# A change to a kernel

A Trainium2 kernel in raw Bass. Each change is traced through the code before it is run; then its result is given, and at the end why.

## The inputs

From the reference program:

~~~python
kernel_name = 'mk_decoder_preln_d1_seqx_r8_9c7a1d'
~~~

The reference program's inputs, by name, type and shape:

~~~text
x: float32 [4, 512, 128]
ctx_768: float32 [4, 32, 96]
L0_attn_W_q: float32 [128, 128]
L0_attn_W_dkv: float32 [128, 32]
L0_attn_W_uk: float32 [32, 128]
L0_attn_W_uv: float32 [32, 128]
L0_attn_W_o: float32 [128, 128]
L0_attn_ln_gamma: float32 [32]
L0_attn_ln_beta: float32 [32]
L0_xattn_Wq: float32 [128, 512]
L0_xattn_Wk: float32 [96, 512]
L0_xattn_Wv: float32 [96, 512]
L0_xattn_Wo: float32 [512, 128]
L0_xattn_bo: float32 [128]
L0_ffn_w_gate: float32 [352, 128]
L0_ffn_w_up: float32 [352, 128]
L0_ffn_w_down: float32 [128, 352]
~~~

## The kernel

This version passes the check below. Parts that the changes do not touch are left out, as marked.

~~~python
import concourse.bass as bass
from concourse import mybir
from contextlib import ExitStack
B, S, DM = 4, 512, 128
P = 128
NT = S // P
H, HD = 16, 8
LAT = 32
NG, GH = 4, 4
XH, XD, XK, CW = 8, 64, 32, 96
XI = XH * XD
FF = 352
BLK = 16
FFB = FF // BLK
WALL = 3 * P + 3 * P + FF
R = 4
RX = R + 1
# ... lines 18 to 25 left out
SPLIT = 6 * HD
Q_PARTS = [(0, 3), (0, 2), (0, 1)]
K_PARTS = [(0, 0, 0), (1, 1), (2,)]
# ... lines 29 to 79 stand in the diff
                  L0_attn_ln_gamma, L0_attn_ln_beta, L0_xattn_Wq, L0_xattn_Wk, L0_xattn_Wv, L0_xattn_Wo,
                  L0_xattn_bo, L0_ffn_w_gate, L0_ffn_w_up, L0_ffn_w_down, rope_cos, rope_sin, out0):
    f32, bf16, i32 = mybir.dt.float32, mybir.dt.bfloat16, mybir.dt.int32
# ... lines 83 to 85 left out
    with ctx:
# ... lines 87 to 92 left out
        def carve(user, shape):
# ... lines 94 to 96 left out
            at = used[user]
            used[user] += size
            assert used[user] <= SPACE
            ap = space[0:shape[0], at:at + size]
# ... lines 101 to 120 left out
        bo = sb("bo", [P, DM])
# ... lines 122 to 152 left out
        xn = sb("xn", [P, NT, DM])
        xnT = sb("xnT", [P, S])
        lat = sb("lat", [P, NT, LAT])
# ... lines 156 to 159 left out
        latn = sb("latn", [P, NT, LAT])
        latT = sb("latT", [P, 2, S])
# ... lines 162 to 174 left out
        attT = late([P, R, P])
        x1 = late([P, R, DM])
        x1b = late([P, RX, DM])
        stats2 = sb("stats2", [P, R, 6])
        mv2 = sb("mv2", [P, R, 2])
        var2 = sb("var2", [P, R])
        rstd2 = sb("rstd2", [P, R])
        xn2 = late([P, R, DM])
        xn2T = late([P, R, P])
        xmax = sb("xmax", [P, R, XH])
        xsh = late([P, R, XH, XK])
        xexp = late([P, R, XH, XK])
        xden = sb("xden", [P, R, XH])
        xrden = sb("xrden", [P, R, XH])
        xprob = late([P, R, XH * XK])
        xprobT = late([P, R, 2 * P])
        x2 = late([P, RX, DM])
        stats3 = sb("stats3", [P, R, 6])
        mv3 = sb("mv3", [P, R, 2])
        var3 = sb("var3", [P, R])
        rstd3 = sb("rstd3", [P, R])
        xn3 = late([P, R, DM])
        scalex = sb("scalex", [P, R, DM // BLK])
        recipx = sb("recipx", [P, R, DM // BLK])
        normx = late([P, R, DM])
        expx = late([P, R, DM])
        dqx = late([P, R, DM])
        dqxT = late([P, R, P])
        tanh = late([P, R, FF])
        gated = late([P, R, FF])
        hid = late([P, R, FF])
        scaleh = sb("scaleh", [P, R, FFB])
        reciph = sb("reciph", [P, R, FFB])
        dqhT = late([P, R, 3 * P])
# ... lines 209 to 214 left out
        banks = misc + stp + mxp + [pvp]
        def bank_of(k, side):
            return side if k < LAST else 2 + k % NT
        names = """va_ready consts_ready ones_ready cross_ready zeros_ready attn_w_loaded ffn_w_loaded xattn_w_loaded
# ... lines 219 to 223 left out
            oTT_mm rsum_d att_d attT_mm attT_d o_mm x1_d stats2_d mv2_d var2_d rstd2_d xn2_d x1b_d xn2T_mm xn2T_d
            sim_mm xmax_d xsh_d xexp_d xden_d xrden_d xprob_d xprobT_mm xprobT_d xo_mm x2_d
            stats3_d mv3_d var3_d rstd3_d xn3_d maxx_d scalex_d recipx_d normx_d clampx_d expx_d sumx_d roundx_d dqx_d
# ... lines 227 to 231 left out
        def wait(eng, name, value):
            if not isinstance(value, int):
                eng.wait_ge(s[name], value)
                eng.nop(nofuse=True)
            elif value > 0:
                eng.wait_ge(s[name], value)
        def blocks(ap):
            return ap.rearrange("p (a c) -> p a c", c=BLK)
        def spread(ap, n):
            return ap.unsqueeze(2).to_broadcast([P, ap.shape[1], n])
        def rope_sum(eng, ops, b, side):
            n = 2 * b + side
            wait(eng, "turned_d", n + 1)
            ops.tensor_tensor(roped[:, side, :], turned[:, side, 0, :], turned[:, side, 1, :], ALU.add)\
# ... lines 246 to 254 left out
            ops.tensor_tensor(parts[:, side, 2, :], rest[:, side, :], parts[:, side, 1, :], ALU.subtract)\
                .then_inc(s["low_d"], 1)
# ... lines 257 to 270 stand in the diff
                sp.dma_start(xin[:, b, :, :], x[b].rearrange("(t p) n -> p t n", p=P)).then_inc(x_loaded[b], 16)
            def store_parts(b, side):
# ... lines 273 to 275 left out
                at = 0
                for n, lot in enumerate((Q_PARTS, K_PARTS)[side]):
                    width = 3 - n
                    dst = parts_dram[side, at:at + width].rearrange("a p n -> p a n")
# ... lines 280 to 284 left out
                    at += width
            def load_stacks(b, half):
                wait(sp, "st_mm", 6 * (NG * b - 2 + 2 * half))
# ... lines 288 to 296 left out
            def place_max(n):
                wait(sp, "nrows_d", n + 1)
                c = GH // 2 * (n % NG)
# ... lines 300 to 317 left out
            for at, src in ((0, L0_ffn_w_gate), (3 * P, L0_ffn_w_up)):
                sp.dma_start(wraw[:, at:at + 2 * P].rearrange("p (c k) -> p c k", c=2),
                             src[0:2 * P].rearrange("(c p) k -> p c k", p=P)).then_inc(s["ffn_w_loaded"], 16)
                sp.dma_start(wraw[0:FF - 2 * P, at + 2 * P:at + 3 * P], src[2 * P:FF]).then_inc(s["ffn_w_loaded"], 16)
# ... lines 322 to 328 left out
            for n in range(-1, NSLOT + 5):
                b, g = n // NG, n % NG
                for k in range(B * NT):
                    if n == min(k, LAST) + 8:
# ... lines 333 to 335 left out
                if in_range(n + 1):
# ... lines 337 to 344 left out
        def _(pool):
# ... lines 346 to 359 left out
            g.memset(latT[:, :, :], 0.0).then_inc(s["consts_ready"], 1)
            def rstd_of(mv, var, rstd, name, sl, n):
                wait(pool, "mv" + name, n + 1)
                g.tensor_scalar(var[:, sl], mv[:, sl, 1], EPS, None, ALU.add).then_inc(s["var" + name], 1)
                wait(pool, "var" + name, n + 1)
                g.tensor_tensor(rstd[:, sl], var[:, sl], halfneg[:, sl], ALU.pow).then_inc(s["rstd" + name], 1)
            def mask_probs(n, pair):
                wait(pool, "probs_d", 6 * n + 3 * pair + 3)
                for j in range(NT):
                    m = probs[n % 2][:, 2 * pair:2 * pair + 2, OFF[j]:OFF[j] + P]
# ... lines 370 to 412 stand in the diff
                if (g_, u) == WHEN[b]["rstd"]:
                    rstd_of(mv1, var1, rstd1, "1_d", slice(0, NT), b)
                if (g_, u) == WHEN[b]["lat_rstd"]:
                    rstd_of(mvl, varl, rstdl, "l_d", slice(0, NT), b)
                if (g_, u) == WHEN[b]["sum0"]:
                    rope_sum(pool, g, b, 0)
                if (g_, u) == WHEN[b]["rest0"]:
                    part_rest(pool, g, b, 0)
                if (g_, u) == WHEN[b]["sum1"]:
                    rope_sum(pool, g, b, 1)
                if (g_, u) == WHEN[b]["low0"]:
                    part_low(pool, g, b, 0)
                if (g_, u) == WHEN[b]["rest1"]:
                    part_rest(pool, g, b, 1)
                if (g_, u) == WHEN[b]["low1"]:
                    part_low(pool, g, b, 1)
            def weights():
                pool.wait_ge(s["w_recip"], 1)
                g.tensor_tensor(blocks(wnorm[:, :]), blocks(wraw[:, :]), spread(wrecip[:, :], BLK), ALU.mult)\
                    .then_inc(s["w_norm"], 1)
                finish_fp4(wnorm[:, :], wexp[:, :], wscale[:, :], wraw[:, :], "w_sum", "w_round", "w_dq", 0)
            project(0, *WHEN[0]["rstd"])
            project(0, *WHEN[0]["lat_rstd"])
            pool.wait_ge(s["latn_d"], 1)
# ... lines 437 to 453 stand in the diff
                return nc.scalar.activation(dst, src, ACT.Copy, scale=scale)
            for dst, src in ((gamma[:, :], L0_attn_ln_gamma.rearrange("(p a) -> p a", a=1)),
# ... lines 456 to 467 left out
            def project(b, g, u):
                if (g, u) == WHEN[b]["xnT"]:
                    act.wait_ge(s["xnT_mm"], b + 1)
                    copy(xnT[:, :], misc[0][:, :]).then_inc(s["xnT_d"], 1)
                if (g, u) == WHEN[b]["lat"]:
                    act.wait_ge(s["lat_mm"], b + 1)
                    wait(act, "latn_d", b)
                    copy(lat[:, :, :], misc[0][:, 0:NT * LAT].rearrange("p (t l) -> p t l", l=LAT))\
                        .then_inc(s["lat_d"], 1)
                if (g, u) == WHEN[b]["latT"]:
# ... lines 478 to 480 left out
                    nc.scalar.activation(latT[0:LAT, b % 2, :], misc[0][0:LAT, :], ACT.Identity, bias=beta[:, :],
                                         scale=gamma[:, :]).then_inc(s["latT_d"], 1)
                for side in range(2):
                    if (g, u) == WHEN[b][f"swap{side}"]:
                        act.wait_ge(s["cos_d"], 2 * b + side + 1)
                        wait(act, "low_d", 2 * b + side - 1)
                        copy(turned[0:P // 2, side, 1, :], banks[ROPE_BANK][P // 2:P, :])
                        copy(turned[P // 2:P, side, 1, :], banks[ROPE_BANK][0:P // 2, :]).then_inc(s["swapped_d"], 1)
                if (g, u) == WHEN[b]["high0"]:
                    high_part(b, 0)
                if (g, u) == WHEN[b]["mid0"]:
                    mid_part(b, 0)
                if (g, u) == WHEN[b]["high1"]:
                    high_part(b, 1)
                if (g, u) == WHEN[b]["mid1"]:
                    mid_part(b, 1)
            def values_in(b):
                act.wait_ge(s["v_mm"], b + 1)
                wait(act, "pv_mm", NG * b)
                copy(va[:, :, :, 0:HD], misc[0][:, :].rearrange("p (t h d) -> p t h d", t=NT, d=HD))\
                    .then_inc(s["va_d"], 1)
            def set_up(step):
                m = misc[(step + 1) % 2]
                act.wait_ge(s["set_mm"], step + 1)
                if step == 0:
                    copy(contextT[:, :], m[0:CW, 0:P]).then_inc(s["set_evac"], 1)
                elif step in (1, 2):
                    src = m[:, :].rearrange("p (c k) -> p c k", c=XI // P)
                    dst = (kx, vx)[step - 1]
                    copy(dst[0:XD, 0, :, :], src[0:XD])
                    copy(dst[XD:P, 1, :, :], src[XD:P]).then_inc(s["set_evac"], 1)
                elif step == 3:
                    copy(xwqT[:, :, :], m[:, :].rearrange("p (c k) -> p c k", c=XI // P)).then_inc(s["set_evac"], 1)
                elif step in (4, 5):
                    for i in range(4):
                        last = copy(wqk[:, :, 4 * (step - 4) + i, :],
                                    m[:, i * P:(i + 1) * P].rearrange("p (b k) -> p b k", k=XK), XSCALE)
                    last.then_inc(s["set_evac"], 1)
                elif step in (6, 7):
                    copy(vwo[:, step - 6, :, :], m[:, :].rearrange("p (b n) -> p b n", b=B)).then_inc(s["set_evac"], 1)
                elif step in (8, 9):
                    copy(wguT[:, step - 8, :], m[:, 0:FF]).then_inc(s["set_evac"], 1)
# ... lines 523 to 525 left out
            def exp_unit(n, u):
                act.wait_ge(s["st_mm"], 6 * n + u + 1)
                if u == 0:
                    wait(act, "pv_mm", n - 1)
                pair, k = u // 3, u % 3
                w = (512, 512, 256)[k]
                nc.scalar.activation(probs[n % 2][:, 2 * pair:2 * pair + 2, 512 * k:512 * k + w],
                                     st2[:, :].rearrange("p (h q) -> p h q", h=2)[:, :, 0:w], ACT.Exp, scale=SCALE)\
                    .then_inc(s["probs_d"], 1)
            def max_rows(n):
                act.wait_ge(s["nrows_mm"], n + 1)
                wait(act, "nrows_placed", 32 * n)
                copy(nrows[:, :], banks[MX_BANK + 2][0:2 * GH, 0:S // 2].bitcast(bf16)).then_inc(s["nrows_d"], 1)
            def values_out(n):
# ... lines 540 to 579 stand in the diff
                    copy(dqhT[0:FF - 2 * P, r, 2 * P:3 * P], banks[bank_of(k, 1)][0:FF - 2 * P, 2 * P:3 * P])\
                        .then_inc(s["dqhT_d"], 1)
# ... lines 582 to 587 left out
            for name in ("xnT", "lat", "swap0", "latT", "high0", "swap1", "mid0"):
                project(0, *WHEN[0][name])
            set_up(0)
            for name in ("high1", "mid1"):
                project(0, *WHEN[0][name])
            act.wait_ge(s["cross_ready"], 1)
            for step in range(1, EARLY):
                set_up(step)
# ... lines 596 to 611 stand in the diff
                        values_in(b)
                    if (n, u) in SET_UP:
                        set_up(EARLY + SET_UP.index((n, u)))
                    for m, _ in value_work(n, u, (4,)):
                        values_out(m)
        @block.vector
        def _(dve):
            v = nc.vector
            def row_stats(src, stats, mv, name, tiles, n, places=None):
                for t, at in zip(tiles, places or tiles):
                    last = v.bn_stats(stats[:, t, :], src[:, at, :])
                last.then_inc(s["stats" + name], 1)
                wait(dve, "stats" + name, n + 1)
                for t in tiles:
                    last = v.bn_aggr(mv[:, t, :], stats[:, t, :])
                last.then_inc(s["mv" + name], 1)
            def norm_rows(src, dst, mv, rstd, name, tiles, n, done, places=None):
                wait(dve, "rstd" + name, n + 1)
                for t, at in zip(tiles, places or tiles):
                    last = v.tensor_scalar(dst[:, t, :], src[:, at, :], mv[:, t, 0:1], rstd[:, t:t + 1],
                                           ALU.subtract, ALU.mult)
                last.then_inc(s[done], 1)
            def block_scale(src, scale, recip, max_name, scale_name, recip_name, n):
                v.tensor_reduce(scale, blocks(src), axis=AX.X, op=ALU.max, apply_absolute_value=True)\
                    .then_inc(s[max_name], 1)
                wait(dve, max_name, n + 1)
                v.tensor_scalar(scale, scale, 1.0 / 6.0, 1e-12, ALU.mult, ALU.max).then_inc(s[scale_name], 1)
                wait(dve, scale_name, n + 1)
                v.reciprocal(recip, scale).then_inc(s[recip_name], 1)
            def round_fp4(norm, expo, norm_name, exp_name, clamp_name, sum_name, n):
# ... lines 642 to 645 left out
                v.tensor_scalar(expo, expo, 1.0, ROUND, ALU.max, ALU.mult).then_inc(s[clamp_name], 1)
                wait(dve, clamp_name, n + 1)
                v.scalar_tensor_tensor(norm, norm, BIT_DOWN, expo, ALU.mult, ALU.add).then_inc(s[sum_name], 1)
            def turn_cos(b, side):
# ... lines 650 to 652 left out
                v.tensor_tensor(turned[:, side, 0, :], banks[ROPE_BANK][:, :], cos[:, :], ALU.mult)\
# ... lines 654 to 659 left out
            def project(b, g, u):
# ... lines 661 to 669 left out
                if (g, u) == WHEN[b]["latn"]:
                    wait(dve, "latT_mm", b)
                    norm_rows(lat, latn, mvl, rstdl, "l_d", range(NT), b, "latn_d")
# ... lines 673 to 686 left out
            def max_unit(n, m):
                dve.wait_ge(s["mx_mm"], 12 * n + m + 1)
                if m == 0:
                    wait(dve, "nlow_d", n)
                i, r, c, k = MAX_UNITS[m]
                w = P * (i + 1)
                wait(dve, "rmax_d", 12 * n + m - 1)
                for e in range(k):
                    last = v.tensor_tensor_reduce(out=summed[:, m % 2, e * w:(e + 1) * w],
                                                  in0=mxp[m % 3][:, e * w:(e + 1) * w], in1=causal[:, S - w:S],
                                                  scale=1.0, scalar=NEG, op0=ALU.add, op1=ALU.max,
                                                  accum_out=rmax[:, i, r, c + e:c + e + 1])
                last.then_inc(s["rmax_d"], 1)
            def max_parts(n):
                dve.wait_ge(s["rmax_d"], 12 * (n + 1))
                wait(dve, "nrows_mm", n)
                v.tensor_copy(nparts[:, :, :, 0, :], rmax[:, :, :, :]).then_inc(s["nhigh_d"], 1)
                dve.wait_ge(s["nhigh_d"], n + 1)
                v.tensor_tensor(nparts[:, :, :, 1, :], rmax[:, :, :, :], nparts[:, :, :, 0, :], ALU.subtract)\
                    .then_inc(s["nlow_d"], 1)
            def normalise(n):
                b, g = n // NG, n % NG
# ... lines 709 to 712 left out
                dve.wait_ge(s["rsum_d"], n + 1)
                wait(dve, "attT_mm", NT * (b - 1))
# ... lines 715 to 783 stand in the diff
                    v.tensor_tensor(outr[:, k % NT, :], banks[bank_of(k, 1)][:, 0:DM], x2[:, k % RX, :], ALU.add)\
                        .then_inc(s["outr_d"], 1)
            v.memset(ks[32:HALF, :, :].rearrange("p c n -> p (c n)").bitcast(f32), TWO_MINUS_ONES)                .then_inc(s["ones_ready"], 1)
            project(0, *WHEN[0]["stats"])
            project(0, *WHEN[0]["xn"])
# ... lines 789 to 793 left out
            for name in ("lat_stats", "turn0", "latn", "sin0"):
                project(0, *WHEN[0][name])
            rope_sum(dve, v, 0, 0)
            project(0, *WHEN[0]["turn1"])
            part_rest(dve, v, 0, 0)
            project(0, *WHEN[0]["sin1"])
# ... lines 800 to 802 left out
            part_low(dve, v, 0, 1)
            weights()
# ... lines 805 to 827 stand in the diff
            reader = [None, None] + 2 * [("probs_d", 6 * NSLOT)] + 4 * [None]
            def claim(bank, name, count):
# ... lines 830 to 832 left out
                return banks[bank]
            def project(b, g, u):
                if (g, u) == WHEN[b]["xnT"]:
                    pe.wait_ge(s["xn_d"], b + 1)
                    m = claim(0, "xnT_d", b + 1)
                    for t in range(NT):
                        last = tr(m[:, t * P:(t + 1) * P], xn[:, t, :], ident[:, :])
                    last.then_inc(s["xnT_mm"], 1)
                if (g, u) == WHEN[b]["lat"]:
                    pe.wait_ge(s["xnT_d"], b + 1)
                    m = claim(0, "lat_d", b + 1)
                    for t in range(NT):
                        last = mm(m[:, t * LAT:(t + 1) * LAT], xnT[:, t * P:(t + 1) * P], wdkv[:, :],
                                  start=True, stop=True)
                    last.then_inc(s["lat_mm"], 1)
                if (g, u) == WHEN[b]["latT"]:
                    pe.wait_ge(s["latn_d"], b + 1)
                    m = claim(0, "latT_d", b + 1)
                    for t in range(NT):
                        last = tr(m[0:LAT, t * P:(t + 1) * P], latn[:, t, :], ident[:, :])
                    last.then_inc(s["latT_mm"], 1)
                for side in range(2):
                    if (g, u) == WHEN[b][f"cos{side}"]:
# ... lines 856 to 858 left out
                        mm(m[:, :], (wq, wuk)[side][:, :], (xnT, latT[:, b % 2, :])[side][:, :], start=True, stop=True)\
                            .then_inc(s["rope_mm"], 1)
            def values_in(b):
                pe.wait_ge(s["latT_d"], b + 1)
                m = claim(0, "va_d", b + 1)
                for t in range(NT):
                    last = mm(m[:, t * P:(t + 1) * P], latT[:, b % 2, t * P:(t + 1) * P], wuv[:, :], start=True, stop=True)
                last.then_inc(s["v_mm"], 1)
            def set_up(step):
                if step == 0:
# ... lines 869 to 871 left out
                wait(pe, "set_evac", (0, 1, 1, 0, 4, 4, 3, 3, 0, 0, 0)[step])
# ... lines 873 to 894 left out
                elif step in (8, 9):
                    for c in range(3):
                        w = min(P, FF - c * P)
                        at = (3 * (step - 8) + c) * P
# ... lines 899 to 904 left out
            def max_pair(n, p):
                b, g = n // NG, n % NG
                if p == 0 and g in (0, 2):
                    pe.wait_ge(s["k_half" + str(g // 2)], 32 * (b + 1))
                    pe.wait_ge(s["q_half" + str(g // 2)], 32 * (b + 1))
                i, _, c0, k = MAX_UNITS[2 * p]
                w = P * (i + 1)
                units = [claim(MX_BANK + m % 3, "rmax_d", 12 * n + m + 1) for m in (2 * p, 2 * p + 1)]
                for e in range(k):
                    c = GH // 2 * g + c0 + e
                    for r in range(2):
                        rows = slice(HALF * r, HALF * r + SPLIT)
                        last = mm(units[r][:, e * w:(e + 1) * w], qs[rows, c, i * P:(i + 1) * P], ks[rows, c, 0:w],
                                  start=True, stop=True)
                        if e == k - 1:
                            last.then_inc(s["mx_mm"], 1)
            def max_rows(n):
                pe.wait_ge(s["nlow_d"], n + 1)
                m = claim(MX_BANK + 2, "nrows_d", n + 1)[0:2 * GH, 0:S // 2].bitcast(bf16)
                for t in range(NT):
                    last = tr(m[:, t * P:(t + 1) * P], nparts[:, t, :, :, :].rearrange("p r a h -> p (r a h)"),
                              identb[:, :])
                last.then_inc(s["nrows_mm"], 1)
            def score_unit(n, u):
                if u == 0:
                    pe.wait_ge(s["nrows_placed"], 32 * (n + 1))
                wait(pe, "probs_d", 6 * n + u)
                pair, k = u // 3, u % 3
                c = GH // 2 * (n % NG) + pair
                for j, at in (((0, 0),), ((1, 0), (3, 384)), ((2, 0),))[k]:
                    for r in range(2):
                        rows = slice(HALF * r, HALF * r + SPLIT + 2)
                        last = mm(stp[r][:, at:at + S - P * j], ks[rows, c, j * P:(j + 1) * P], qs[rows, c, j * P:S],
                                  start=True, stop=True)
                last.then_inc(s["st_mm"], 1)
            def values(n, j):
                if j == 0:
                    pe.wait_ge(s["masked_d"], 2 * (n + 1))
                    pe.wait_ge(s["va_d"], n // NG + 1)
                    claim(PV_BANK, "oT_d", n + 1)
                for i in range(GH):
                    last = mm(pvp[32 * i:32 * i + 32, j * P:S], va[:, j, GH * (n % NG) + i, :],
# ... lines 947 to 950 left out
            def values_turned(n):
                pe.wait_ge(s["oT_d"], n + 1)
                m = claim(PV_BANK, "att_d", n + 1)
# ... lines 954 to 1016 stand in the diff
                        w = min(P, FF - c * P)
                        last = mm(m[:, 0:DM], dqhT[0:w, k % R, c * P:(c + 1) * P], wdT[0:w, c, :],
                                  start=(c == 0), stop=(c == 2))
                    last.then_inc(s["down_mm"], 1)
            pe.wait_ge(s["consts_ready"], 2)
            project(0, *WHEN[0]["xnT"])
            pe.wait_ge(s["attn_w_loaded"], 16 * 9)
            project(0, *WHEN[0]["lat"])
            pe.wait_ge(s["w_sorted"], 1)
            for name in ("cos0", "latT", "cos1"):
                project(0, *WHEN[0][name])
            for step in range(EARLY):
                set_up(step)
            for p in range(6):
# ... lines 1031 to 1057 stand in the diff
                        else:
                            values_turned(m)
_INS = ['x', 'ctx_768', 'L0_attn_W_q', 'L0_attn_W_dkv', 'L0_attn_W_uk', 'L0_attn_W_uv', 'L0_attn_W_o',
# ... lines 1061 to 1086 left out
~~~

## The check

Each version is built for the chip and then run in the instruction-level simulator with its race detector on. The run must end, and the outputs must be finite and agree with the reference within bounds. A version can fail by a data race, a semaphore race, a deadlock, NaN or inf, wrong values, a read of memory that it has not written, or a refusal by the build. The simulator fills memory that was never written with NaN and refuses most reads of bytes that still belong to an earlier tile. The race detector takes semaphore waits and drains, with what follows from them, as order. Queue order serves between TensorE's matmuls and transposes, except in the row-tile case below; on another engine it does not order a compute instruction's write after an earlier compute instruction's read, whatever the distance. It also counts as data races, when nothing orders them, two engines on one PSUM bank and 32-partition quadrant, reads included; two matmuls from different row tiles of one tiling mode into one bank and quadrant; and two Pool instructions in which different Q7 cores both read or both write the same 16 partitions, the cores being counted from each operand's start partition. A wait on an engine's compute instruction covers its earlier compute instructions. Most reads of SBUF or PSUM bytes last written under another tensor's name are refused, padding included.

## Change 1, to the kernel above

~~~diff
--- before.py
+++ after.py
@@ -29,51 +29,59 @@
 OFF = [0, 512, 1024, 896]
 MX_BANK, PV_BANK = 4, 7
 NSLOT = B * NG
-STAGGER = 2
-LEAD = 6
 LAST = (B - 1) * NT
 SPACE = 2 * RX * P + R * (9 * P + 4 * XH * XK + 3 * FF + 3 * P)
-MAX_STEPS = [((0, 3),), ((0, 4),), ((0, 5), (0, 6)), ((0, 7), (0, 8)), ((0, 9),), ((0, 10), (0, 11)), (), ((1, 0),),
-             ((1, 1),), ((1, 2),)]
-PAIR_STEPS = [((0, 2),), (), ((0, 3),), ((0, 4),), ((0, 5),), (), (), ((1, 0),), ((1, 1),), ()]
-SCORE_STEPS = [0, 1, 3, 5, 6, 8]
-MASK_STEPS = [4, 9]
+STEPS = 20
+MAX_AT = [-26, -24, -22, -20, -18, -16, -16, -14, -14, -12, -10, -10]
+PAIR_AT = [-26, -24, -20, -16, -14, -12]
+SCORE_AT = [0, 2, 6, 10, 12, 16]
+MASK_AT = [8, 18]
+PARTS_AT, MAX_ROWS_AT = -8, -6
+VALUES_AT = [30, 34, 36, 38, 38, 40, 42]
+LAST_VALUES_AT = {NSLOT - 2: [24, 28, 30, 34, 36, 38, 38], NSLOT - 1: [20, 22, 24, 26, 26, 28, 28]}
+ROW = {"attT": 4, "attT_out": 4, "o": 8, "x1": 8, "rstd2": 10, "x1b": 10, "xn2": 14, "xn2T": 18, "xn2T_out": 18,
+       "sim": 22, "xmax": 22, "xsub": 22, "xexp": 24, "xden": 26, "xprob": 28, "xprobT": 30, "xprobT_out": 30, "xo": 34,
+       "x2": 34, "rstd3": 34, "xn3": 38, "scalex": 38, "normx": 38, "roundx": 40, "finishx": 40, "dqxT": 46,
+       "dqxT_out": 46, "gate": 48, "tanh": 48, "gated": 50, "up": 52, "hid": 52, "scaleh": 52, "normh": 54,
+       "roundh": 56, "finishh": 58, "dqhT": 62, "dqhT_out": 62, "down": 64, "out": 64}
+LAST_ROW = ROW
+ROW_AT = [STEPS * (k + 5) for k in range(LAST)] + [STEPS * (LAST + 5) - 12 + 4 * k for k in range(NT)]
+RANK_AT = dict(ROW)
+RANK = {name: i for i, name in enumerate(ROW)}
 HALF = 64
 TWO_MINUS_ONES = -(1.0 + 0xBF80 * 2.0 ** -23)
-MAX_PARTS, MAX_ROWS = 6, 7
 WHEN = {}
-WHEN[1] = {"stats": (0, 0), "rstd": (0, 0), "xn": (0, 2), "xnT": (0, 3), "lat": (0, 4), "lat_stats": (0, 6),
-           "lat_rstd": (0, 6), "latn": (0, 8), "latT": (0, 9),
-           "cos0": (0, 5), "turn0": (0, 7), "swap0": (0, 8), "sin0": (0, 9), "sum0": (1, 0), "high0": (1, 1),
-           "rest0": (1, 2), "mid0": (1, 3), "low0": (1, 4),
-           "cos1": (1, 1), "turn1": (1, 3), "swap1": (1, 4), "sin1": (1, 5), "sum1": (1, 6), "high1": (1, 7),
-           "rest1": (1, 7), "mid1": (1, 8), "low1": (1, 8)}
+WHEN[1] = {"stats": (0, 0), "rstd": (0, 0), "xn": (0, 4), "xnT": (0, 6), "lat": (0, 8), "lat_stats": (0, 12),
+           "lat_rstd": (0, 12), "latn": (0, 16), "latT": (0, 18),
+           "cos0": (0, 10), "turn0": (0, 14), "swap0": (0, 16), "sin0": (0, 18), "sum0": (1, 0), "high0": (1, 2),
+           "rest0": (1, 4), "mid0": (1, 6), "low0": (1, 8),
+           "cos1": (1, 2), "turn1": (1, 6), "swap1": (1, 8), "sin1": (1, 10), "sum1": (1, 12), "high1": (1, 14),
+           "rest1": (1, 14), "mid1": (1, 16), "low1": (1, 16)}
 WHEN[0] = WHEN[1]
-WHEN[2] = {"stats": (-1, 0), "rstd": (-1, 0), "xn": (-1, 2), "xnT": (-1, 3), "lat": (-1, 4), "lat_stats": (-1, 6),
-           "lat_rstd": (-1, 6), "latn": (-1, 8), "latT": (-1, 9),
-           "cos0": (-1, 5), "turn0": (-1, 6), "swap0": (-1, 7), "sin0": (-1, 8), "sum0": (-1, 9), "high0": (0, 0),
-           "rest0": (0, 1), "mid0": (0, 2), "low0": (0, 3),
-           "cos1": (0, 1), "turn1": (0, 2), "swap1": (0, 3), "sin1": (0, 4), "sum1": (0, 5), "high1": (0, 6),
-           "rest1": (0, 6), "mid1": (0, 7), "low1": (0, 7)}
-WHEN[3] = {"stats": (-1, 0), "rstd": (-1, 0), "xn": (-1, 2), "xnT": (-1, 3), "lat": (-1, 4), "lat_stats": (-1, 7),
-           "lat_rstd": (-1, 7), "latn": (0, 0), "latT": (0, 3),
-           "cos0": (-1, 7), "turn0": (-1, 8), "swap0": (-1, 9), "sin0": (0, 0), "sum0": (0, 1), "high0": (0, 2),
-           "rest0": (0, 3), "mid0": (0, 4), "low0": (0, 5),
-           "cos1": (0, 7), "turn1": (0, 8), "swap1": (0, 9), "sin1": (1, 0), "sum1": (1, 1), "high1": (1, 2),
-           "rest1": (1, 3), "mid1": (1, 4), "low1": (1, 5)}
+WHEN[2] = {"stats": (-1, 0), "rstd": (-1, 0), "xn": (-1, 4), "xnT": (-1, 6), "lat": (-1, 8), "lat_stats": (-1, 12),
+           "lat_rstd": (-1, 12), "latn": (-1, 16), "latT": (-1, 18),
+           "cos0": (-1, 10), "turn0": (-1, 12), "swap0": (-1, 14), "sin0": (-1, 16), "sum0": (-1, 18), "high0": (0, 0),
+           "rest0": (0, 2), "mid0": (0, 4), "low0": (0, 6),
+           "cos1": (0, 2), "turn1": (0, 4), "swap1": (0, 6), "sin1": (0, 8), "sum1": (0, 10), "high1": (0, 12),
+           "rest1": (0, 12), "mid1": (0, 14), "low1": (0, 14)}
+WHEN[3] = {"stats": (-1, 0), "rstd": (-1, 0), "xn": (-1, 4), "xnT": (-1, 6), "lat": (-1, 8), "lat_stats": (-1, 14),
+           "lat_rstd": (-1, 14), "latn": (0, 0), "latT": (0, 6),
+           "cos0": (-1, 14), "turn0": (-1, 16), "swap0": (-1, 18), "sin0": (0, 0), "sum0": (0, 2), "high0": (0, 4),
+           "rest0": (0, 6), "mid0": (0, 8), "low0": (0, 10),
+           "cos1": (0, 14), "turn1": (0, 16), "swap1": (0, 18), "sin1": (1, 0), "sum1": (1, 2), "high1": (1, 4),
+           "rest1": (1, 6), "mid1": (1, 8), "low1": (1, 10)}
 VALUES_IN = (1, 0)
-def value_steps(n):
-    if n < NSLOT - 2:
-        return (5, 7, 8, 9, 9, 10, 11)
-    return (2, 4, 5, 7, 8, 9, 9) if n < NSLOT - 1 else (0, 1, 2, 3, 3, 4, 4)
 def value_work(n, u, steps):
     work = []
-    for m in (n - 2, n - 1):
-        if 0 <= m < NSLOT:
-            work += [(m, i) for i in steps if 10 * (m + 1) + value_steps(m)[i] == 10 * n + u]
+    for m in range(max(n - 2, 0), min(n + 1, NSLOT)):
+        at = LAST_VALUES_AT.get(m, VALUES_AT)
+        work += [(m, i) for i in steps if STEPS * m + at[i] == STEPS * n + u]
     return work
+def ahead_work(n, u, table):
+    return [(m, i) for m in range(max(n, 0), min(n + 3, NSLOT)) for i, at in enumerate(table)
+            if STEPS * m + at == STEPS * n + u]
 EARLY = 8
-SET_UP = [(2, 1), (2, 4), (2, 8)]
+SET_UP = [(2, 2), (2, 8), (2, 16)]
 MAX_UNITS = [(3, 0, 0, 1), (3, 1, 0, 1), (3, 0, 1, 1), (3, 1, 1, 1), (2, 0, 0, 1), (2, 1, 0, 1), (2, 0, 1, 1),
              (2, 1, 1, 1), (1, 0, 0, 2), (1, 1, 0, 2), (0, 0, 0, 2), (0, 1, 0, 2)]
 def decoder_layer(nc, x, ctx_768, L0_attn_W_q, L0_attn_W_dkv, L0_attn_W_uk, L0_attn_W_uv, L0_attn_W_o,
@@ -257,14 +265,12 @@
         block = ctx.enter_context(nc.Block())
         def in_range(k):
             return 0 <= k < NSLOT
-        def row_work(n, u):
+        def row_work(steps, n, u):
             work = []
             for k in range(B * NT):
-                first = 10 * (k + 5) if k < LAST else 10 * (LAST + 5) - LEAD + STAGGER * (k - LAST)
-                at = 10 * n + u - first
-                if 0 <= at < 40:
-                    work.append(("abcd"[at // 10], k, at % 10))
-            return sorted(work, key=lambda w: ("dcab".index(w[0]), w[1]))
+                table = ROW if k < LAST else LAST_ROW
+                work += [(name, k) for name in steps if ROW_AT[k] + table[name] == STEPS * n + u]
+            return sorted(work, key=lambda w: ("dcab".index("abcd"[min(RANK_AT[w[0]] // STEPS, 3)]), w[1], RANK[w[0]]))
         @block.sync
         def _(sp):
             def load_x(b):
@@ -370,43 +376,40 @@
                     last = g.affine_select(out=m, in_=m, compare_op=ALU.is_ge, fill=0.0, base=0,
                                            pattern=[[0, 2], [1, P]], channel_multiplier=-1)
                 last.then_inc(s["masked_d"], 1)
-            def stage_a(k, u):
-                r = k % R
-                if u == 5:
-                    rstd_of(mv2, var2, rstd2, "2_d", slice(r, r + 1), k)
-                    wait(pool, "x1_d", k + 1)
-                    wait(pool, "x2_d", k - RX + 1)
-                    g.tensor_tensor(x1b[:, k % RX, :], x1[:, r, :], bo[:, :], ALU.add).then_inc(s["x1b_d"], 1)
-            def stage_b(k, u):
-                r = k % R
-                if u == 4:
-                    wait(pool, "xrden_d", k + 1)
-                    wait(pool, "xprobT_mm", k - R + 1)
-                    g.tensor_tensor(xprob[:, r, :].rearrange("p (h k) -> p h k", k=XK), xexp[:, r, :, :],
-                                    spread(xrden[:, r, :], XK), ALU.mult).then_inc(s["xprob_d"], 1)
-                if u == 7:
-                    rstd_of(mv3, var3, rstd3, "3_d", slice(r, r + 1), k)
-                if u == 9:
-                    wait(pool, "recipx_d", k + 1)
-                    wait(pool, "dqx_d", k - R + 1)
-                    g.tensor_tensor(blocks(normx[:, r, :]), blocks(xn3[:, r, :]), spread(recipx[:, r, :], BLK),
-                                    ALU.mult).then_inc(s["normx_d"], 1)
             def finish_fp4(norm, expo, scale, dst, sum_name, round_name, dq_name, n):
                 wait(pool, sum_name, n + 1)
                 g.tensor_tensor(norm, norm, expo, ALU.subtract).then_inc(s[round_name], 1)
                 wait(pool, round_name, n + 1)
                 g.tensor_tensor(blocks(dst), blocks(norm), spread(scale, BLK), ALU.mult).then_inc(s[dq_name], 1)
-            def stage_c(k, u):
+            def row(k, step):
                 r = k % R
-                if u == 0:
+                if step == "rstd2":
+                    rstd_of(mv2, var2, rstd2, "2_d", slice(r, r + 1), k)
+                if step == "x1b":
+                    wait(pool, "x1_d", k + 1)
+                    wait(pool, "x2_d", k - RX + 1)
+                    g.tensor_tensor(x1b[:, k % RX, :], x1[:, r, :], bo[:, :], ALU.add).then_inc(s["x1b_d"], 1)
+                if step == "xprob":
+                    wait(pool, "xrden_d", k + 1)
+                    wait(pool, "xprobT_mm", k - R + 1)
+                    g.tensor_tensor(xprob[:, r, :].rearrange("p (h k) -> p h k", k=XK), xexp[:, r, :, :],
+                                    spread(xrden[:, r, :], XK), ALU.mult).then_inc(s["xprob_d"], 1)
+                if step == "rstd3":
+                    rstd_of(mv3, var3, rstd3, "3_d", slice(r, r + 1), k)
+                if step == "normx":
+                    wait(pool, "recipx_d", k + 1)
+                    wait(pool, "dqx_d", k - R + 1)
+                    g.tensor_tensor(blocks(normx[:, r, :]), blocks(xn3[:, r, :]), spread(recipx[:, r, :], BLK),
+                                    ALU.mult).then_inc(s["normx_d"], 1)
+                if step == "finishx":
                     wait(pool, "dqxT_mm", k - R + 1)
                     finish_fp4(normx[:, r, :], expx[:, r, :], scalex[:, r, :], dqx[:, r, :], "sumx_d", "roundx_d",
                                "dqx_d", k)
-                if u == 7:
+                if step == "normh":
                     wait(pool, "reciph_d", k + 1)
                     g.tensor_tensor(blocks(tanh[:, r, :]), blocks(hid[:, r, :]), spread(reciph[:, r, :], BLK),
                                     ALU.mult).then_inc(s["normh_d"], 1)
-                if u == 9:
+                if step == "finishh":
                     finish_fp4(tanh[:, r, :], gated[:, r, :], scaleh[:, r, :], hid[:, r, :], "sumh_d", "roundh_d",
                                "dqh_d", k)
             def project(b, g_, u):
@@ -437,17 +440,15 @@
             g.memset(kx[:, :, :, :], 0.0)
             g.memset(vx[:, :, :, :], 0.0).then_inc(s["cross_ready"], 1)
             weights()
-            stages = {"a": stage_a, "b": stage_b, "c": stage_c}
+            steps = ("rstd2", "x1b", "xprob", "rstd3", "normx", "finishx", "normh", "finishh")
             for n in range(NSLOT + 5):
-                b, g_ = n // NG, n % NG
-                for u in range(10):
-                    for stage, k, step in row_work(n, u):
-                        if stage in stages:
-                            stages[stage](k, step)
+                for u in range(STEPS):
+                    for step, k in row_work(steps, n, u):
+                        row(k, step)
                     for ahead in range(1, B):
                         project(ahead, n - NG * (ahead - 1), u)
-                    if in_range(n) and u in MASK_STEPS:
-                        mask_probs(n, MASK_STEPS.index(u))
+                    for m, i in ahead_work(n - 1, u + STEPS, MASK_AT):
+                        mask_probs(m, i)
         @block.scalar
         def _(act):
             def copy(dst, src, scale=1.0):
@@ -540,40 +541,34 @@
                 act.wait_ge(s["pv_mm"], n + 1)
                 wait(act, "oTT_mm", n - 1)
                 copy(oT[:, n % G2, :], pvp[:, :]).then_inc(s["oT_d"], 1)
-            def stage_a(k, u):
+            def row(k, step):
                 r = k % R
-                if u == 2:
+                if step == "attT_out":
                     act.wait_ge(s["attT_mm"], k + 1)
                     wait(act, "o_mm", k - R + 1)
                     copy(attT[:, r, :], banks[bank_of(k, 0)][:, 0:P]).then_inc(s["attT_d"], 1)
-                if u == 9:
+                if step == "xn2T_out":
                     act.wait_ge(s["xn2T_mm"], k + 1)
                     wait(act, "sim_mm", k - R + 1)
                     copy(xn2T[:, r, :], banks[bank_of(k, 0)][:, 0:P]).then_inc(s["xn2T_d"], 1)
-            def stage_b(k, u):
-                r = k % R
-                if u == 2:
+                if step == "xexp":
                     act.wait_ge(s["xsh_d"], k + 1)
                     wait(act, "xprob_d", k - R + 1)
                     nc.scalar.activation(xexp[:, r, :, :], xsh[:, r, :, :], ACT.Exp).then_inc(s["xexp_d"], 1)
-                if u == 5:
+                if step == "xprobT_out":
                     act.wait_ge(s["xprobT_mm"], k + 1)
                     wait(act, "xo_mm", k - R + 1)
                     copy(xprobT[:, r, :], banks[bank_of(k, 0)][:, 0:2 * P]).then_inc(s["xprobT_d"], 1)
-            def stage_c(k, u):
-                r = k % R
-                if u == 3:
+                if step == "dqxT_out":
                     act.wait_ge(s["dqxT_mm"], k + 1)
                     wait(act, "up_mm", k - R + 1)
                     copy(dqxT[:, r, :], banks[bank_of(k, 1)][:, 0:P]).then_inc(s["dqxT_d"], 1)
-                if u == 4:
+                if step == "tanh":
                     act.wait_ge(s["gate_mm"], k + 1)
                     wait(act, "dqh_d", k - R + 1)
                     nc.scalar.activation(tanh[:, r, :], banks[bank_of(k, 1)][:, 0:FF], ACT.Tanh, scale=0.5)\
                         .then_inc(s["tanh_d"], 1)
-            def stage_d(k, u):
-                r = k % R
-                if u == 1:
+                if step == "dqhT_out":
                     act.wait_ge(s["dqhT_mm"], k + 1)
                     wait(act, "down_mm", k - R + 1)
                     copy(dqhT[:, r, 0:2 * P], banks[bank_of(k, 1)][:, 0:2 * P])
@@ -596,16 +591,16 @@
             max_rows(0)
             act.wait_ge(s["va_ready"], 2)
             values_in(0)
-            stages = {"a": stage_a, "b": stage_b, "c": stage_c, "d": stage_d}
+            steps = ("attT_out", "xn2T_out", "xexp", "xprobT_out", "dqxT_out", "tanh", "dqhT_out")
             for n in range(NSLOT + 5):
                 b, g = n // NG, n % NG
-                for u in range(10):
-                    if u == MAX_ROWS and in_range(n + 1):
-                        max_rows(n + 1)
-                    if in_range(n) and u in SCORE_STEPS:
-                        exp_unit(n, SCORE_STEPS.index(u))
-                    for stage, k, step in row_work(n, u):
-                        stages[stage](k, step)
+                for u in range(STEPS):
+                    for m, _ in ahead_work(n, u, [MAX_ROWS_AT]):
+                        max_rows(m)
+                    for m, i in ahead_work(n - 1, u + STEPS, SCORE_AT):
+                        exp_unit(m, i)
+                    for step, k in row_work(steps, n, u):
+                        row(k, step)
                     for ahead in range(1, B):
                         project(ahead, n - NG * (ahead - 1), u)
                     if 0 < b < B and (g, u) == VALUES_IN:
@@ -715,69 +710,67 @@
                 total = rsum[:, n % G2, :].rearrange("p (t h) -> p t h", t=NT).unsqueeze(3)
                 v.tensor_tensor(att[:, b % G2, :, GH * g:GH * g + GH, :], o[:, :, :, 0:HD],
                                 total.to_broadcast([P, NT, GH, HD]), ALU.mult).then_inc(s["att_d"], 1)
-            def stage_a(k, u):
+            def row(k, step):
                 r = k % R
-                if u == 4:
+                if step == "x1":
                     dve.wait_ge(s["o_mm"], k + 1)
                     wait(dve, "x1b_d", k - R + 1)
                     v.tensor_tensor(x1[:, r, :], banks[bank_of(k, 0)][:, 0:DM], xin[:, k // NT, k % NT, :], ALU.add)\
                         .then_inc(s["x1_d"], 1)
                     dve.wait_ge(s["x1_d"], k + 1)
                     row_stats(x1, stats2, mv2, "2_d", [r], k)
-                if u == 7:
+                if step == "xn2":
                     wait(dve, "xn2T_mm", k - R + 1)
                     norm_rows(x1, xn2, mv2, rstd2, "2_d", [r], k, "xn2_d")
-            def stage_b(k, u):
-                r = k % R
-                if u == 1:
+                sim = banks[bank_of(k, 0)][:, 0:XH * XK].rearrange("p (h k) -> p h k", k=XK)
+                if step == "xmax":
                     dve.wait_ge(s["sim_mm"], k + 1)
-                    sim = banks[bank_of(k, 0)][:, 0:XH * XK].rearrange("p (h k) -> p h k", k=XK)
                     v.tensor_reduce(xmax[:, r, :], sim, axis=AX.X, op=ALU.max).then_inc(s["xmax_d"], 1)
+                if step == "xsub":
                     dve.wait_ge(s["xmax_d"], k + 1)
                     wait(dve, "xexp_d", k - R + 1)
                     v.tensor_tensor(xsh[:, r, :, :], sim, spread(xmax[:, r, :], XK), ALU.subtract)\
                         .then_inc(s["xsh_d"], 1)
-                if u == 3:
+                if step == "xden":
                     dve.wait_ge(s["xexp_d"], k + 1)
                     v.tensor_reduce(xden[:, r, :], xexp[:, r, :, :], axis=AX.X, op=ALU.add).then_inc(s["xden_d"], 1)
                     dve.wait_ge(s["xden_d"], k + 1)
                     wait(dve, "xprob_d", k - R + 1)
                     v.reciprocal(xrden[:, r, :], xden[:, r, :]).then_inc(s["xrden_d"], 1)
-                if u == 7:
+                if step == "x2":
                     dve.wait_ge(s["xo_mm"], k + 1)
                     dve.wait_ge(s["x1b_d"], k + 1)
                     wait(dve, "outr_d", k - RX + 1)
                     v.tensor_tensor(x2[:, k % RX, :], banks[bank_of(k, 0)][:, 0:DM], x1b[:, k % RX, :], ALU.add).then_inc(s["x2_d"], 1)
                     dve.wait_ge(s["x2_d"], k + 1)
                     row_stats(x2, stats3, mv3, "3_d", [r], k, [k % RX])
-                if u == 9:
+                if step == "xn3":
                     wait(dve, "normx_d", k - R + 1)
                     norm_rows(x2, xn3, mv3, rstd3, "3_d", [r], k, "xn3_d", [k % RX])
+                if step == "scalex":
                     wait(dve, "xn3_d", k + 1)
                     wait(dve, "dqx_d", k - R + 1)
                     block_scale(xn3[:, r, :], scalex[:, r, :], recipx[:, r, :], "maxx_d", "scalex_d", "recipx_d", k)
-            def stage_c(k, u):
-                r = k % R
-                if u == 0:
+                if step == "roundx":
                     wait(dve, "roundx_d", k - R + 1)
                     round_fp4(normx[:, r, :], expx[:, r, :], "normx_d", "expx_d", "clampx_d", "sumx_d", k)
-                if u == 5:
+                if step == "gated":
                     dve.wait_ge(s["tanh_d"], k + 1)
                     wait(dve, "roundh_d", k - R + 1)
                     v.scalar_tensor_tensor(gated[:, r, :], tanh[:, r, :], 1.0, banks[bank_of(k, 1)][:, 0:FF], ALU.add, ALU.mult)\
                         .then_inc(s["gated_d"], 1)
-                if u == 6:
+                if step == "hid":
                     dve.wait_ge(s["up_mm"], k + 1)
                     wait(dve, "dqhT_mm", k - R + 1)
                     v.scalar_tensor_tensor(hid[:, r, :], gated[:, r, :], 0.5, banks[bank_of(k, 1)][:, 0:FF], ALU.mult, ALU.mult)\
                         .then_inc(s["hid_d"], 1)
+                if step == "scaleh":
                     dve.wait_ge(s["hid_d"], k + 1)
                     wait(dve, "dqh_d", k - R + 1)
                     block_scale(hid[:, r, :], scaleh[:, r, :], reciph[:, r, :], "maxh_d", "scaleh_d", "reciph_d", k)
-                if u == 8:
+                if step == "roundh":
                     round_fp4(tanh[:, r, :], gated[:, r, :], "normh_d", "exph_d", "clamph_d", "sumh_d", k)
-            def stage_d(k, u):
-                if u == 2:
+                if step == "out":
                     dve.wait_ge(s["down_mm"], k + 1)
                     if k >= NT:
                         dve.wait_ge(stored[k % NT], 16 * (k // NT))
@@ -805,23 +798,23 @@
             for m in range(12):
                 max_unit(0, m)
             max_parts(0)
-            for m in range(3):
-                max_unit(1, m)
-            stages = {"a": stage_a, "b": stage_b, "c": stage_c, "d": stage_d}
+            for m in range(12):
+                if STEPS + MAX_AT[m] < 0:
+                    max_unit(1, m)
+            steps = ("x1", "xn2", "xmax", "xsub", "xden", "x2", "xn3", "scalex", "roundx", "gated", "hid", "scaleh",
+                     "roundh", "out")
             for n in range(NSLOT + 5):
-                b, g = n // NG, n % NG
-                for u in range(10):
-                    if u == MAX_PARTS and in_range(n + 1):
-                        max_parts(n + 1)
+                for u in range(STEPS):
+                    for m, _ in ahead_work(n, u, [PARTS_AT]):
+                        max_parts(m)
                     for m, _ in value_work(n, u, (6,)):
                         normalise(m)
-                    for stage, k, step in row_work(n, u):
-                        stages[stage](k, step)
+                    for step, k in row_work(steps, n, u):
+                        row(k, step)
                     for ahead in range(1, B):
                         project(ahead, n - NG * (ahead - 1), u)
-                    for ahead, m in MAX_STEPS[u]:
-                        if in_range(n + 1 + ahead):
-                            max_unit(n + 1 + ahead, m)
+                    for m, i in ahead_work(n, u, MAX_AT):
+                        max_unit(m, i)
         @block.tensor
         def _(pe):
             mm, tr = nc.tensor.matmul, nc.tensor.transpose
@@ -954,63 +947,58 @@
                 for t in range(NT):
                     last = tr(m[:, t * P:(t + 1) * P], oT[:, n % G2, t * P:(t + 1) * P], ident[:, :])
                 last.then_inc(s["oTT_mm"], 1)
-            def stage_a(k, u):
+            def row(k, step):
                 r, b, t = k % R, k // NT, k % NT
-                if u == 2:
+                if step == "attT":
                     pe.wait_ge(s["att_d"], NG * (b + 1))
                     m = claim(bank_of(k, 0), "attT_d", k + 1)
                     tr(m[:, 0:P], att[:, b % G2, t, :, :].rearrange("p h d -> p (h d)"), ident[:, :])\
                         .then_inc(s["attT_mm"], 1)
-                if u == 4:
+                if step == "o":
                     pe.wait_ge(s["attT_d"], k + 1)
                     m = claim(bank_of(k, 0), "x1_d", k + 1)
                     mm(m[:, 0:DM], attT[:, r, :], wo[:, :], start=True, stop=True).then_inc(s["o_mm"], 1)
-                if u == 9:
+                if step == "xn2T":
                     pe.wait_ge(s["xn2_d"], k + 1)
                     m = claim(bank_of(k, 0), "xn2T_d", k + 1)
                     tr(m[:, 0:P], xn2[:, r, :], ident[:, :]).then_inc(s["xn2T_mm"], 1)
-            def stage_b(k, u):
-                r, b = k % R, k // NT
-                if u == 1:
+                if step == "sim":
                     pe.wait_ge(s["xn2T_d"], k + 1)
                     m = claim(bank_of(k, 0), "xsh_d", k + 1)
                     mm(m[:, 0:XH * XK], xn2T[:, r, :], wqk[:, b, :, :].rearrange("p h k -> p (h k)"),
                        start=True, stop=True).then_inc(s["sim_mm"], 1)
-                if u == 5:
+                if step == "xprobT":
                     pe.wait_ge(s["xprob_d"], k + 1)
                     m = claim(bank_of(k, 0), "xprobT_d", k + 1)
                     for c in range(2):
                         last = tr(m[:, c * P:(c + 1) * P], xprob[:, r, c * P:(c + 1) * P], ident[:, :])
                     last.then_inc(s["xprobT_mm"], 1)
-                if u == 7:
+                if step == "xo":
                     pe.wait_ge(s["xprobT_d"], k + 1)
                     m = claim(bank_of(k, 0), "x2_d", k + 1)
                     for c in range(2):
                         last = mm(m[:, 0:DM], xprobT[:, r, c * P:(c + 1) * P], vwo[:, c, b, :],
                                   start=(c == 0), stop=(c == 1))
                     last.then_inc(s["xo_mm"], 1)
-            def stage_c(k, u):
-                r = k % R
-                if u == 3:
+                if step == "dqxT":
                     pe.wait_ge(s["dqx_d"], k + 1)
                     m = claim(bank_of(k, 1), "dqxT_d", k + 1)
                     tr(m[:, 0:P], dqx[:, r, :], ident[:, :]).then_inc(s["dqxT_mm"], 1)
-                if u == 4:
+                if step == "gate":
                     pe.wait_ge(s["dqxT_d"], k + 1)
                     m = claim(bank_of(k, 1), "gated_d", k + 1)
                     mm(m[:, 0:FF], dqxT[:, r, :], wguT[:, 0, :], start=True, stop=True).then_inc(s["gate_mm"], 1)
-                if u == 6:
+                if step == "up":
                     m = claim(bank_of(k, 1), "hid_d", k + 1)
                     mm(m[:, 0:FF], dqxT[:, r, :], wguT[:, 1, :], start=True, stop=True).then_inc(s["up_mm"], 1)
-            def stage_d(k, u):
-                if u == 1:
+                if step == "dqhT":
                     pe.wait_ge(s["dqh_d"], k + 1)
                     m = claim(bank_of(k, 1), "dqhT_d", k + 1)
                     for c in range(3):
                         w = min(P, FF - c * P)
                         last = tr(m[0:w, c * P:(c + 1) * P], hid[:, k % R, c * P:c * P + w], ident[:, :])
                     last.then_inc(s["dqhT_mm"], 1)
-                if u == 2:
+                if step == "down":
                     pe.wait_ge(s["dqhT_d"], k + 1)
                     m = claim(bank_of(k, 1), "outr_d", k + 1)
                     for c in range(3):
@@ -1031,27 +1019,27 @@
                 max_pair(0, p)
             max_rows(0)
             values_in(0)
-            for p in range(2):
-                max_pair(1, p)
-            stages = {"a": stage_a, "b": stage_b, "c": stage_c, "d": stage_d}
+            for p in range(6):
+                if STEPS + PAIR_AT[p] < 0:
+                    max_pair(1, p)
+            steps = ("attT", "o", "xn2T", "sim", "xprobT", "xo", "dqxT", "gate", "up", "dqhT", "down")
             for n in range(NSLOT + 5):
                 b, g = n // NG, n % NG
-                for u in range(10):
-                    if in_range(n) and u in SCORE_STEPS:
-                        score_unit(n, SCORE_STEPS.index(u))
-                    if u == MAX_ROWS and in_range(n + 1):
-                        max_rows(n + 1)
-                    for stage, k, step in row_work(n, u):
-                        stages[stage](k, step)
+                for u in range(STEPS):
+                    for m, i in ahead_work(n - 1, u + STEPS, SCORE_AT):
+                        score_unit(m, i)
+                    for m, _ in ahead_work(n, u, [MAX_ROWS_AT]):
+                        max_rows(m)
+                    for step, k in row_work(steps, n, u):
+                        row(k, step)
                     for ahead in range(1, B):
                         project(ahead, n - NG * (ahead - 1), u)
                     if 0 < b < B and (g, u) == VALUES_IN:
                         values_in(b)
                     if (n, u) in SET_UP:
                         set_up(EARLY + SET_UP.index((n, u)))
-                    for ahead, p in PAIR_STEPS[u]:
-                        if in_range(n + 1 + ahead):
-                            max_pair(n + 1 + ahead, p)
+                    for m, p in ahead_work(n, u, PAIR_AT):
+                        max_pair(m, p)
                     for m, i in value_work(n, u, (0, 1, 2, 3, 5)):
                         if i < NT:
                             values(m, i)
~~~

### Trace

1. The hunks, in order.
- Constants: the slot grid goes from 10 to `STEPS = 20` sub-steps. `MAX_STEPS`, `PAIR_STEPS`, `SCORE_STEPS`, `MASK_STEPS` and `value_steps` become offset tables. New are `ROW`, `ROW_AT`, `RANK` and `ahead_work`. `WHEN` and `SET_UP` are rescaled, and `VALUES_IN = (1, 0)` is kept.
- `row_work`: takes a step list and has a new sort key.
- Pool: stages become `row`, and `mask_probs` is placed by `ahead_work(n - 1, u + STEPS, MASK_AT)`.
- ACT: `row`, `max_rows` and `exp_unit` are placed by tables.
- DVE: `row`, with old steps split into xmax/xsub, xn3/scalex and hid/scaleh. The `max_unit` prologue and loop are rewritten.
- PE: `row`, and the `max_pair` prologue and loop are rewritten.
- No buffer, bank, shape or semaphore is added or removed. Only the emission order per engine can change.

2. Global time is T = 20n + u, and the old time was t = 10n + u. The question is whether every item lands at T = 2t, in the same order within a sub-step.

3. `WHEN` and `SET_UP`: each u is doubled, for example `"xn": (0, 2)` to `(0, 4)`, `"latT": (-1, 9)` to `(-1, 18)` and `"low1": (1, 5)` to `(1, 10)`. All three tables were compared entry by entry and match. `SET_UP` (2,1),(2,4),(2,8) becomes (2,2),(2,8),(2,16). `VALUES_IN` has u = 0, which doubling leaves at 0.

4. `ROW` against the old stages, offset 2·(10·stage + u):
- Stage a: attT 4, o/x1 8, rstd2/x1b 10, xn2 14, xn2T 18.
- Stage b: sim/xmax/xsub 22, xexp 24, xden 26, xprob 28, xprobT 30, xo/x2/rstd3 34, xn3/scalex/normx 38.
- Stage c: roundx/finishx 40, dqxT 46, gate/tanh 48, gated 50, up/hid/scaleh 52, normh 54, roundh 56, finishh 58.
- Stage d: dqhT 62, down/out 64.
Every value equals the table. Each name in the four `steps` tuples is a key of `ROW`, so no lookup fails at build.

5. `ROW_AT`: for k < 12 it is 20(k+5), twice `10 * (k + 5)`. For the last four rows, the old first was 170 − 6 + 2(k−12) = 164, 166, 168, 170. The new values are 340 − 12 + 4j = 328, 332, 336, 340, exactly double. The last item is at 340 + 64 = 404, so n = 20, u = 4, inside `range(NSLOT + 5)`, which runs 0..20.

6. Sort key: `RANK_AT // STEPS` gives a for 4..18, b for 22..38, c for 40..58 and d for 62..64. The order "dcab", then k, is the old key. Within one row, `RANK` follows dict order: rstd2 before x1b, xmax before xsub, xn3 before scalex, hid before scaleh. That is the order of the old bodies. Both halves of a split share stage and k, so nothing falls between them. At T = 350, row 12 emits xmax then xsub (328 + 22), and row 14 has xn2 (336 + 14). Stage a sorts before b, so xn2 comes first, as at old t = 175.

7. The split DVE bodies keep their waits.
- xsub has `dve.wait_ge(s["xmax_d"], k + 1)` before reading `xmax`, and `wait(dve, "xexp_d", k - R + 1)` before writing `xsh`.
- scalex has `wait(dve, "xn3_d", k + 1)` and `wait(dve, "dqx_d", k - R + 1)`.
- scaleh has `dve.wait_ge(s["hid_d"], k + 1)` and `wait(dve, "dqh_d", k - R + 1)`.
- `sim` is now formed on every DVE `row` call. It is a view of 256 columns of the bank and emits nothing.
- xsub's PSUM read is covered by the `sim_mm` wait just before it on the same engine. PE's next claim of that bank waits on the recorded reader `"xsh_d", k + 1`, through the `claim` body, which is left out.

8. Scores and masks: `ahead_work(n - 1, u + 20, T)` scans m in `range(max(n-1,0), min(n+2,16))` with 20m + at = 20n + u. With at in 0..18, only m = n matches.
- n = 0: m = 0, u = 0, 2, 6, 10, 12, 16, double the old 0, 1, 3, 5, 6, 8.
- n = 15: the range is 14..15, so m = 15 is found.
- n = 16: the range holds only 15, which would need at ≥ 20, so there is no match.
- Masks fall at 8 and 18, double 4 and 9.
The totals remain 96 for `st_mm` and `probs_d`, which agrees with `("probs_d", 6 * NSLOT)`.

9. `max_rows` and `max_parts`: at = −6 gives m = n+1, u = 14 (old 7). At = −8 gives u = 12 (old 6). For m = 0 the time is negative, so only the prologue emits it. At n = 14, m = 15 lies in 14..15. At n = 15 nothing matches.

10. `MAX_AT` for slot m, relative to 20m. Old `(1,0),(1,1),(1,2)` at u = 7, 8, 9 of n = m−2 give −26, −24, −22. Old ahead 0 at n = m−1 gives −20 + 2u:
- unit 3: −20; unit 4: −18; units 5, 6: −16; units 7, 8: −14; unit 9: −12; units 10, 11: −10.
The table matches. `ahead_work` reaches m = n+2, since the range ends at n+3. The prologue test `20 + MAX_AT[m] < 0` holds for −26, −24, −22, so units 0..2, as before. Unit 3 gives 0, is not in the prologue, and is emitted at n = 0, u = 0 with m = 1. No unit is doubled or lost, so the `rmax_d` count of 12 per slot holds.

11. `PAIR_AT`: old (1,0) at u = 7 is −26 and (1,1) at u = 8 is −24. Pair 2 at u = 0 is −20, pair 3 at u = 2 is −16, pair 4 at u = 3 is −14, and pair 5 at u = 4 is −12. These match. The prologue takes p = 0, 1 for slot 1, the old `range(2)`. At n = 13, slot 15 gets pairs 0 and 1 at u = 14 and 16.

12. Values: the old offset was 10 + step from 10m.
- General: 15, 17, 18, 19, 19, 20, 21, doubled 30, 34, 36, 38, 38, 40, 42.
- m = 14: 12, 14, 15, 17, 18, 19, 19, doubled 24, 28, 30, 34, 36, 38, 38.
- m = 15: 10, 11, 12, 13, 13, 14, 14, doubled 20, 22, 24, 26, 26, 28, 28.
All three equal the tables. The range now includes m = n, but every at ≥ 20 exceeds u ≤ 19, so it adds nothing. m still ascends.

13. Order inside a sub-step is kept on each engine. ACT runs max_rows, exp, rows, project. DVE runs parts, normalise, rows, project, max units. PE runs score, max_rows, rows, project, values_in, set_up, pairs, values. Pool runs rows, project, mask. The `b, g` line is dropped from the Pool and DVE loops, and the printed loop bodies do not use those names. Inside DVE's `row`, `k // NT` is used directly. The SP loop counts n only and is untouched. Odd u emit nothing.

14. Weighing: every table maps to exactly twice the old time, with equal tie-breaks, so each engine's instruction stream and waits should be identical to the passing version. No fault was found to rank. The riskiest point is the xsub read of `sim`, now apart from xmax. It is closed by `RANK` keeping the two adjacent and by `dve.wait_ge(s["xmax_d"], k + 1)`. The forecast is a pass.

Verdict before the run: it passes the check (chance of passing: 96 in 100).

### Result

The version passed the check.

## Why change 1 passed

A near version deadlocked:

~~~text
DeadlockException: Deadlock detected!
simulate(): machine quiescent with 18 timeline(s) still parked — deadlock:
  core 0 I-1020: parked on SemWait { wait: SyncWait { sync_type: semaphore, id: 162, ant_name: Some("st_mm"), wait_mode: sem_ge_imm, wait_value: Some(5), wait_reg: None }, receive_overhead_ns: 8 }
  core 0 I-1912: parked on SemWait { wait: SyncWait { sync_type: semaphore, id: 155, ant_name: Some("mx_mm"), wait_mode: sem_ge_imm, wait_value: Some(25), wait_reg: None }, receive_overhead_ns: 11 }
[cut]
~~~

From that version to this one:

~~~diff
--- before.py
+++ after.py
@@ -38,6 +38,6 @@
 MASK_AT = [8, 18]
 PARTS_AT, MAX_ROWS_AT = -8, -6
-VALUES_AT = [10, 14, 16, 18, 18, 20, 22]
-LAST_VALUES_AT = {NSLOT - 2: [4, 8, 10, 14, 16, 18, 18], NSLOT - 1: [20, 22, 24, 26, 26, 28, 28]}
+VALUES_AT = [30, 34, 36, 38, 38, 40, 42]
+LAST_VALUES_AT = {NSLOT - 2: [24, 28, 30, 34, 36, 38, 38], NSLOT - 1: [20, 22, 24, 26, 26, 28, 28]}
 ROW = {"attT": 4, "attT_out": 4, "o": 8, "x1": 8, "rstd2": 10, "x1b": 10, "xn2": 14, "xn2T": 18, "xn2T_out": 18,
        "sim": 22, "xmax": 22, "xsub": 22, "xexp": 24, "xden": 26, "xprob": 28, "xprobT": 30, "xprobT_out": 30, "xo": 34,
~~~

The change is a re-timing: every table entry equals twice the old sub-step time, so each engine keeps its queue order. The easiest place to break it is the base of the value tables. The old test was `10 * (m + 1) + value_steps(m)[i]`, while the new one is `STEPS * m + at[i]`, so the one-slot delay must sit inside `VALUES_AT = [30, 34, 36, 38, 38, 40, 42]`.

The near version had `[10, 14, 16, 18, 18, 20, 22]`, 20 too small. `values(0, 0)` then lands on PE at sub-step 10 of slot 0, after `score_unit(0, 3)`, and runs `pe.wait_ge(s["masked_d"], 2 * (n + 1))`, needing 2. The second mask waits for `probs_d` 6, which needs exp units 4 and 5. Their score units stand at sub-steps 12 and 16, behind the blocked PE wait, so `st_mm` stops at 4. `exp_unit(0, 4)` waits for 6·0 + 4 + 1 = 5, likely I-1020, parked on `st_mm` 5. I-1912 on `mx_mm` 25 is likely `max_unit(2, 0)` (12·2 + 1), whose pair is due at sub-step 14.

The rule comes from the code: a wait may not precede, on its own queue, the instructions that its increment depends on. At offset 30 all six score units are issued first.

The trace in hindsight. Step 12 decided it: it carried the `(m + 1)` of the old `value_work` into the offsets and recovered 30, 34, 36, 38, 38, 40, 42, the line on which the near version hung. Steps 3 to 5 and 8 to 11 closed the other tables. Step 7 rested on the left-out body of `claim` for the wait on `xsh_d`, and the remark in step 13 on the SP loop rested on left-out lines. The simulator pass settles both for the check, and settles nothing about the chip.

To carry over. When a schedule is rewritten from per-slot steps to absolute offset tables, recompute each entry from the old formula including any base such as `(m + 1)`. Then confirm that no engine's wait moves ahead of the instructions on its own queue that feed that semaphore.
